# A change to a kernel

A Trainium2 kernel in raw Bass. Each change is traced through the code before it is run; then its result is given, and at the end why.

## The inputs

From the reference program:

~~~python
kernel_name = 'mk_xattn_seq_d2_seqx_r2_433d2f'
~~~

The reference program's inputs, by name, type and shape:

~~~text
x: float32 [4, 1024, 512]
ctx_1024: float32 [4, 1024, 512]
L0_xattn_Wq1: float32 [16, 512, 32]
L0_xattn_Wk1: float32 [16, 512, 32]
L0_xattn_Wv1: float32 [16, 512, 32]
L0_xattn_Wq2: float32 [16, 512, 32]
L0_xattn_Wk2: float32 [16, 512, 32]
L0_xattn_Wv2: float32 [16, 512, 32]
L0_xattn_ln1_g: float32 [512]
L0_xattn_ln1_b: float32 [512]
L0_xattn_ln2_g: float32 [512]
L0_xattn_ln2_b: float32 [512]
L0_xattn_ln3_g: float32 [512]
L0_xattn_ln3_b: float32 [512]
L0_xattn_fc1_w: float32 [512, 512]
L0_xattn_fc1_b: float32 [512]
L0_xattn_fc2_w: float32 [512, 512]
L0_xattn_fc2_b: float32 [512]
~~~

## The kernel

This version passes the check below. Parts that the changes do not touch are left out, as marked.

~~~python
from contextlib import ExitStack
from dataclasses import dataclass
import numpy as np
import concourse.bass as bass
from concourse import mybir
F32 = mybir.dt.float32
F32R = mybir.dt.float32r
ALU = mybir.AluOpType
ACT = mybir.ActivationFunctionType
AX = mybir.AxisListType
P = 128
B, S, D, H = 4, 1024, 512, 16
# ... lines 13 to 17 left out
HPG = P // DK
NG = H // HPG
GROUPS = B * NG
# ... lines 21 to 26 left out
def wait(eng, sem, value):
    if isinstance(value, int) and value <= 0:
        return
    eng.wait_ge(sem, value)
# ... lines 31 to 58 left out
def project(nc, stage, q_src, kv_src, key_mask, wq, wk, wv, sel, iota, scr):
    q_split, k_split, v_heads, len_mask = scr
    with ExitStack() as ctx:
# ... lines 62 to 69 left out
        keep = s.sb("keep", [P, S]) if key_mask is not None else None
# ... lines 71 to 105 left out
        def _(sp):
# ... lines 107 to 109 left out
            def load_source(b, kv):
                k = 2 * b + kv
                if kv and key_mask is not None:
# ... lines 113 to 236 left out
        def _(dve):
# ... lines 238 to 243 left out
            def split_source(b, kv):
                k = 2 * b + kv
                wait(dve, pj_done, BLOCKS * b if kv else BLOCKS * (b - 1) + 8)
                for h in range(NS):
                    cols = slice(h * HALF, (h + 1) * HALF)
                    dve.wait_ge(raw_in[h], 16 * (k + 1))
                    if kv and key_mask is not None:
# ... lines 251 to 306 left out
def attend(nc, stage, causal, ident, tri, scr, z_t, den, norm=None):
    q_split, k_split, v_heads, len_mask = scr
    HEADS = GROUPS * HPG
    RING = 4
    HALVES = 2
    E_BANKS = 3
    READY = 5 if norm else 3
# ... lines 314 to 327 left out
        whole = [(i, HALF, ((i, HALF, S),)) for i in range(4)]
# ... lines 329 to 336 left out
    FIRST = half_end[HALVES // 2 - 1]
    BASE = {20 + 5 * c: c for c in range(NC)} if norm else {}
# ... lines 339 to 345 left out
    with ExitStack() as ctx:
# ... lines 347 to 360 left out
        if norm:
# ... lines 362 to 379 left out
        v_in = [s.sem(f"v_in{i}") for i in range(RING)]
        mx_done = s.sem("mx_done")
        mx_read = s.sem("mx_read")
        turn_done, row_hi_done, row_lo_done = s.sem("turn_done"), s.sem("row_hi_done"), s.sem("row_lo_done")
        row_in = [s.sem(f"row_in{i}") for i in range(2)]
        et_done = s.sem("et_done")
        exp_done = s.sem("exp_done")
        cut_done = s.sem("cut_done")
        sum_done = s.sem("sum_done")
        av_done = s.sem("av_done")
        acc_copied = s.sem("acc_copied")
        z_out = [s.sem(f"z_out{i}") for i in range(2)]
        if norm:
            w_in, w_hi_done, w_lo_done = s.sem("w_in"), s.sem("w_hi_done"), s.sem("w_lo_done")
            norm_in, x_in, z_in = s.sem("norm_in"), [s.sem(f"x_in{i}") for i in range(2)], s.sem("z_in")
            den_in, den_turned, rden_done = s.sem("den_in"), s.sem("den_turned"), s.sem("rden_done")
            abs_done, keep0_done = s.sem("abs_done"), s.sem("keep0_done")
            abs1_done, keep1_done = s.sem("abs1_done"), s.sem("keep1_done")
            z_turned, zn_done, y_done = s.sem("z_turned"), s.sem("zn_done"), s.sem("y_done")
            stats_done, mv_done, ve_done = s.sem("stats_done"), s.sem("mv_done"), s.sem("ve_done")
            rstd_done, negated, offset_done = s.sem("rstd_done"), s.sem("negated"), s.sem("offset_done")
            xn_done, gained, x1_done = s.sem("xn_done"), s.sem("gained"), s.sem("x1_done")
            x1_turned, x1t_hi, x1t_lo = s.sem("x1_turned"), s.sem("x1t_hi"), s.sem("x1t_lo")
            x1_out = [s.sem(f"x1_out{i}") for i in range(2)]
        def beside(n, later):
            return BASE.get(n - later)
        def mx_order():
            def head(n, groups):
                for group in groups if n < HEADS else ():
                    yield tuple((n, j) for j in group)
            yield from head(0, EARLY)
            for n in range(HEADS):
                yield from head(n, LATE)
                yield from head(n + 1, EARLY)
        place, number, freed = {}, {}, {}
        last_in = [0, 0]
        for b, group in enumerate(mx_order()):
            for e, tile in enumerate(group):
                place[tile], number[tile], freed[tile] = (b % 2, e * HALF), len(number), last_in[b % 2]
            last_in[b % 2] = len(number)
        def scores(n, j, a, z):
            buffer, at = place[n, j]
            return mx[buffer][:, at + a:at + z]
        def bank_order():
# ... lines 424 to 437 stand in the diff
        def bank_of(*user):
            return et[user_number[user] % E_BANKS]
        def turned(n):
            return bank_of("row", n)[0:NC, 0:P]
        def weights(n, i, a, z):
            buffer, first = home(i)
            return pt[n % 2][buffer][:, a - first:z - first]
        block = s.block()
        @block.sync
        def _(sp):
            q_rows = [q_split[part, :, :].rearrange("(n k) s -> n k s", k=DK) for part in range(2)]
            k_rows = [k_split[part, :, :].rearrange("(n k) s -> n k s", k=DK) for part in range(2)]
            def load(n):
                u = n % RING
                wait(sp, et_done, NE * (n - 3))
                for r, part in enumerate((0, 0, 1)):
                    sp.dma_start(f32(kst[u][r * DK:(r + 1) * DK, :]), k_rows[part][n, :, :]).then_inc(qk_in[u], 16)
                for r, part in enumerate((0, 1, 0)):
                    sp.dma_start(f32(qst[u][r * DK:(r + 1) * DK, :]), q_rows[part][n, :, :]).then_inc(qk_in[u], 16)
                sp.dma_start(f32(kst[u][3 * DK:K_MAX, :]), len_mask[n, :].unsqueeze(0)).then_inc(qk_in[u], 16)
                wait(sp, av_done, HALVES * (n - 3))
                sp.dma_start(vst[u][:, :], v_heads[n, :, :]).then_inc(v_in[u], 16)
            def max_rows(n):
                sp.wait_ge(row_hi_done, n + 1)
                sp.dma_start(f32(qst[n % RING][K_MAX:K_MAX + 1, :]), f32(row_hi[n % 2][:, :])).then_inc(row_in[n % 2], 16)
                sp.wait_ge(row_lo_done, n + 1)
                sp.dma_start(f32(qst[n % RING][K_MAX + 1:K_EXP, :]), f32(row_lo[n % 2][:, :])).then_inc(row_in[n % 2], 16)
            def store(n):
                sp.wait_ge(acc_copied, n + 1)
                rows = z_t[n // H, n % H * DK:(n % H + 1) * DK, :].rearrange("d (r x) -> r d x", r=HPG)
# ... lines 468 to 481 stand in the diff
                if n == 12:
# ... lines 483 to 494 stand in the diff
                    sp.dma_start(norm.x1_rows[0, c * P:(c + 1) * P, :], x[c % 2][:, :]).then_inc(x1_out[c % 2], 16)
            for n in range(2):
                sp.wait_ge(q_ones, n + 1)
                sp.wait_ge(k_ones, n + 1)
                load(n)
                if causal and n == 0:
                    sp.dma_start(tri_sb[:, :], tri).then_inc(consts_in, 16)
            sp.wait_ge(q_ones, RING)
            sp.wait_ge(k_ones, RING)
            max_rows(0)
            for n in range(HEADS):
                if n + 2 < HEADS:
# ... lines 507 to 516 stand in the diff
                sp.wait_ge(z_out[i], 16 * (HPG + 1) * HEADS // 2)
                if norm:
                    sp.wait_ge(x1_out[i], 16 * NC // 2)
        @block.tensor
        def _(pe):
            def max_tiles(n, group):
                for j in group if n < HEADS else ():
                    if j == EARLY[0][0]:
                        pe.wait_ge(qk_in[n % RING], 7 * 16 * (n // RING + 1))
                    wait(pe, mx_read, freed[n, j])
                    for a, z in query_tile_blocks(j):
                        last = pe.matmul(scores(n, j, a, z), qst[n % RING][0:K_MAX, j * P:(j + 1) * P],
                                         kst[n % RING][0:K_MAX, a:z], start=True, stop=True)
                    last.then_inc(mx_done, 1)
            def bank_free(*user):
                number = user_number[user] - E_BANKS
                if number >= 0:
                    kind, k = users[number]
                    if kind == "row":
                        pe.wait_ge(row_lo_done, k + 1)
                    elif kind == "den":
                        pe.wait_ge(rden_done, 1)
                    elif kind == "z":
                        pe.wait_ge(zn_done, k + 1)
                    elif kind == "x1":
                        pe.wait_ge(x1t_lo, k + 1)
# ... lines 543 to 549 stand in the diff
                        last = pe.transpose(bank_of("den", 0)[:, c * H:(c + 1) * H], den_sb[:, row_block(c, True)], ident[0:H, 0:H])
                    last.then_inc(den_turned, 1)
                c = beside(n, 0)
                if c is not None:
                    pe.wait_ge(z_in, 16 * (c + 1))
                    bank_free("z", c)
# ... lines 556 to 562 stand in the diff
                    for d in range(ND):
                        last = pe.transpose(bank_of("x1", c)[:, d * P:(d + 1) * P], x[c % 2][:, d * P:(d + 1) * P], ident[:, :])
                    last.then_inc(x1_turned, 1)
            def turn_max(n):
                pe.wait_ge(mx_read, number[n, LATE[-1][-1]] + 1)
                bank_free("row", n)
                pe.transpose(turned(n), shift[n % 2][:, :], ident[:, :]).then_inc(turn_done, 1)
            def exp_block(n, k):
                if k == 0:
                    pe.wait_ge(row_in[n % 2], 32 * (n // 2 + 1))
                bank_free(n, k)
                at = 0
                for i, a, z in BLOCKS[k][2]:
                    last = pe.matmul(bank_of(n, k)[:, at:at + z - a], kst[n % RING][0:K_EXP, i * P:(i + 1) * P],
                                     qst[n % RING][0:K_EXP, a:z], start=True, stop=True)
                    at += z - a
                last.then_inc(et_done, 1)
            def quarters(at, lhs, rhs, present, start):
                last = None
                for r in range(HPG):
                    j = query_blocks(r)
                    halves = [a for a in range(2) if present(j[a])]
                    if not halves:
                        continue
                    lo, hi = halves[0], halves[-1]
                    blocks = rhs(j[lo] * P, (j[hi] + 1) * P).rearrange("p (j s) -> p j s", s=P)
                    dst = acc[r * DK:(r + 1) * DK, at + lo * P:at + (hi + 1) * P].rearrange("p (a s) -> p a s", s=P)
                    last = pe.matmul(dst, lhs, blocks[:, ::j[1] - j[0], :], start=start, stop=False,
                                     tile_position=(0, r * DK), skip_group_check=True)
                return last
            def sums(rhs, present):
                return quarters(2 * P, ones[:, :], rhs, present, False)
            def pair_sum(n, p):
                pe.wait_ge(sum_done, PAIRS * n + p + 1)
                sums(lambda a, z: weights(n, 2 * p, a, z), lambda j: j == 2 * p)
                return sums(lambda a, z: pair[n % 2][p][:, a:z], lambda j: j > 2 * p)
            def values(n, h):
                if h == 0:
                    pe.wait_ge(v_in[n % RING], 16 * (n // RING + 1))
                    wait(pe, acc_copied, n)
                pe.wait_ge(exp_done, NE * n + half_end[h])
                if causal:
                    pe.wait_ge(cut_done, NC * n + NC // HALVES * (h + 1))
                for i in TILES[h]:
                    last = quarters(0, vst[n % RING][:, i * DK:(i + 1) * DK], lambda a, z: weights(n, i, a, z),
                                    from_tile(i), i == 0)
                if causal:
                    for p in range(1, PAIRS) if h else range(1):
                        last = pair_sum(n, p)
                elif h == 0:
                    last = sums(lambda a, z: weights(n, 0, a, z), from_tile(0))
                else:
                    pe.wait_ge(sum_done, LINKS * (n + 1))
                    for c in range(2):
                        last = sums(lambda a, z: chain[n % 2][c][:, a:z], from_tile(0))
                last.then_inc(av_done, 1)
            def causal_head(n):
                max_tiles(n + 1, LATE[0])
                exp_block(n, 0)
                exp_block(n, 1)
                max_tiles(n + 1, LATE[1])
                exp_block(n, 2)
# ... lines 625 to 635 stand in the diff
                max_tiles(n + 2, EARLY[1])
                exp_block(n, 7)
                exp_block(n, 8)
                max_tiles(n + 2, EARLY[2])
                values(n, 0)
            def full_head(n):
                for x in range(4):
                    max_tiles(n + 1, LATE[x])
                    exp_block(n, 2 * x)
                    exp_block(n, 2 * x + 1)
                if n:
                    values(n - 1, 1)
                if n + 1 < HEADS:
                    turn_max(n + 1)
                for x in range(4):
                    max_tiles(n + 2, EARLY[x])
                    exp_block(n, 8 + 2 * x)
                    exp_block(n, 9 + 2 * x)
                values(n, 0)
            pe.wait_ge(ready, READY)
            for group in EARLY + LATE:
                max_tiles(0, group)
            turn_max(0)
            for group in EARLY:
                max_tiles(1, group)
            for n in range(HEADS):
                if causal:
                    causal_head(n)
                else:
                    full_head(n)
            values(HEADS - 1, 1)
        @block.scalar
        def _(act):
            def exps(n, k):
                m = NE * n + k
                buffer, at, parts = BLOCKS[k]
                width = sum(z - a for _, a, z in parts)
                if k == 0:
                    wait(act, av_done, HALVES * (n - 1))
                act.wait_ge(et_done, m + 1)
                act.activation(pt[n % 2][buffer][:, at:at + width], bank_of(n, k)[:, 0:width], ACT.Exp, scale=SCALE)\
                   .then_inc(exp_done, 1)
            def copy_acc(n):
                act.wait_ge(av_done, HALVES * (n + 1))
                wait(act, z_out[n % 2], 16 * (HPG + 1) * (n // 2))
                act.activation(acc_sb[n % 2][:, :], acc[:, :], ACT.Copy).then_inc(acc_copied, 1)
            def norm_ops(n, k):
                if k == 2 and beside(n, -1) is not None:
                    c = beside(n, -1)
                    act.wait_ge(x_in[c % 2], 16 * (c // 2 + 1))
                    wait(act, abs_done, c)
                    wait(act, abs1_done, c - 1)
                    act.activation(abs_out[:, :], x[c % 2][:, :], ACT.Abs, accum_out=abs_sum[c % 2][:, 0:1]).then_inc(abs_done, 1)
                if k == 2 and beside(n, 3) is not None:
                    c = beside(n, 3)
# ... lines 691 to 698 stand in the diff
                if k == 2 and beside(n, 5) is not None:
                    c = beside(n, 5)
                    act.wait_ge(x1_done, c + 1)
                    act.wait_ge(abs_done, min(NC, c + 2))
                    wait(act, abs1_done, c)
                    act.activation(abs_out[:, :], x[c % 2][:, :], ACT.Abs, accum_out=abs_sum[c % 2][:, 1:2]).then_inc(abs1_done, 1)
            act.wait_ge(ready, READY)
            for n in range(HEADS):
                for k in range(NE):
                    if k == half_end[0] and n:
                        copy_acc(n - 1)
                    if norm:
                        norm_ops(n, k)
                    exps(n, k)
            copy_acc(HEADS - 1)
        @block.gpsimd
        def _(pool):
            def cut(n, i):
                pool.wait_ge(exp_done, NE * n + written[i])
                part = weights(n, i, i * P, (i + 1) * P)
                pool.affine_select(out=part, in_=part, pattern=[[1, P]], compare_op=ALU.is_ge,
                                   fill=0.0, base=0, channel_multiplier=-1).then_inc(cut_done, 1)
            def add_pair(n, p):
                a = (2 * p + 1) * P
                pool.wait_ge(cut_done, NC * n + 1 + max(CUTS.index(2 * p), CUTS.index(2 * p + 1)))
                pool.wait_ge(exp_done, NE * n + max(written[2 * p], written[2 * p + 1]))
                pool.tensor_tensor(pair[n % 2][p][:, a:], weights(n, 2 * p, a, S), weights(n, 2 * p + 1, a, S),
                                   ALU.add).then_inc(sum_done, 1)
            def add_link(n, i):
                c = (i + 1) % 2
                first = CHAINS[c][1]
                pool.wait_ge(exp_done, NE * n + written[i])
                if i > first:
                    pool.wait_ge(sum_done, LINKS * n + i - 4)
                so_far = pt[n % 2][CHAINS[c][0]] if i == first else chain[n % 2][c]
                pool.tensor_tensor(chain[n % 2][c][:, :], so_far[:, :], pt[n % 2][i][:, :], ALU.add).then_inc(sum_done, 1)
            def norm_offset(c):
                i = c % 2
                pool.wait_ge(ve_done, c + 1)
                pool.tensor_tensor(rs[i][:, 1:2], rs[i][:, 0:1], neg_half[:, :], ALU.pow).then_inc(rstd_done, 1)
                pool.tensor_tensor(rs[i][:, 2:3], mv[i][:, 0:1], minus[:, :], ALU.mult).then_inc(negated, 1)
                pool.wait_ge(rstd_done, c + 1)
                pool.wait_ge(negated, c + 1)
                pool.tensor_tensor(rs[i][:, 3:4], rs[i][:, 2:3], rs[i][:, 1:2], ALU.mult).then_inc(offset_done, 1)
# ... lines 743 to 745 left out
                pool.wait_ge(xn_done, c + 1)
                pool.tensor_tensor(x[c % 2][:, :], x[c % 2][:, :], g_sb[:, :], ALU.mult).then_inc(gained, 1)
            def norm_shift(c):
                pool.wait_ge(gained, c + 1)
                pool.tensor_tensor(x[c % 2][:, :], x[c % 2][:, :], b_sb[:, :], ALU.add).then_inc(x1_done, 1)
            for i in range(RING):
                pool.memset(f32(kst[i][3 * DK:P, :]), 1.0).then_inc(k_ones, 1)
            pool.wait_ge(k_ones, RING)
            if norm:
                pool.wait_ge(ready, READY)
            for n in range(HEADS):
                if beside(n, 2) is not None:
                    norm_offset(beside(n, 2))
                if beside(n, 4) is not None:
                    norm_gain(beside(n, 4))
                if causal:
                    for i in TILES[0]:
                        cut(n, i)
                    add_pair(n, 0)
                    if beside(n, 4) is not None:
                        norm_shift(beside(n, 4))
                    for i in TILES[1]:
                        cut(n, i)
                    for p in range(1, PAIRS):
                        add_pair(n, p)
                else:
                    for i in range(3, NC):
                        add_link(n, i)
        @block.vector
        def _(dve):
            def reduce_tiles(n, group):
                for j in group if n < HEADS else ():
                    dve.wait_ge(mx_done, number[n, j] + 1)
                    out = shift[n % 2][:, j:j + 1]
                    if causal:
                        end = (j + 1) * P
                        dve.tensor_tensor_reduce(out=scores(n, j, 0, end), in0=scores(n, j, 0, end),
                                                 in1=tri_sb[:, S - end:S], scale=-1.0, scalar=3e38, op0=ALU.add,
                                                 op1=ALU.min, accum_out=out).then_inc(mx_read, 1)
                    else:
                        dve.tensor_reduce(out, scores(n, j, 0, S), AX.X, ALU.max, negate=True).then_inc(mx_read, 1)
            def max_rows(n):
                dve.wait_ge(turn_done, n + 1)
                wait(dve, row_in[n % 2], 32 * (n // 2))
                dve.tensor_copy(row_hi[n % 2][:, :], turned(n)).then_inc(row_hi_done, 1)
# ... lines 791 to 797 stand in the diff
                c = beside(n, 0)
                if c is not None:
                    if c == 0:
                        dve.wait_ge(rden_done, 1)
                    dve.wait_ge(z_turned, c + 1)
                    dve.tensor_tensor(z[:, :, :].rearrange("p d (e k) -> p (d e) k", k=DK),
                                      bank_of("z", c)[:, :].rearrange("p (h k) -> p h k", h=H),
                                      rden[:, c, :].unsqueeze(2).broadcast_to([P, H, DK]), ALU.mult).then_inc(zn_done, 1)
                c = beside(n, 1)
# ... lines 807 to 813 stand in the diff
                    dve.tensor_tensor(norm.src[1][:, :, cols], bank_of("x1", c)[:, :].rearrange("p (t s) -> p t s", t=ND),
                                      f32(norm.src[0][:, :, cols]), ALU.subtract).then_inc(x1t_lo, 1)
            def norm_late(n):
                if n == 10:
                    dve.wait_ge(w_in, 16 * ND)
                    dve.tensor_copy(norm.w_hi[:, :, :], w_raw[:, :, :]).then_inc(w_hi_done, 1)
                if n in (11, 12, 13, 14):
                    d = n - 11
                    dve.wait_ge(w_hi_done, 1)
                    dve.tensor_tensor(norm.w_lo[:, d, :], w_raw[:, d, :], f32(norm.w_hi[:, d, :]), ALU.subtract).then_inc(w_lo_done, 1)
                c = beside(n, 0)
                if c is not None:
                    dve.wait_ge(abs_done, c + 1)
                    dve.tensor_scalar(norm.keep0[:, c, :], abs_sum[c % 2][:, 0:1], 0.0, None, ALU.is_gt).then_inc(keep0_done, 1)
                    dve.wait_ge(keep0_done, c + 1)
                    dve.wait_ge(zn_done, c + 1)
                    dve.scalar_tensor_tensor(x[c % 2][:, :], z[:, :, :].rearrange("p d s -> p (d s)"), norm.keep0[:, c, :],
                                             x[c % 2][:, :], ALU.mult, ALU.add).then_inc(y_done, 1)
                c = beside(n, 1)
                if c is not None:
                    i = c % 2
                    dve.wait_ge(stats_done, c + 1)
                    dve.bn_aggr(mv[i][:, :], stats[i][:, :]).then_inc(mv_done, 1)
                    dve.wait_ge(mv_done, c + 1)
                    dve.tensor_scalar(rs[i][:, 0:1], mv[i][:, 1:2], EPS, None, ALU.add).then_inc(ve_done, 1)
                c = beside(n, 5)
                if c is not None:
                    dve.wait_ge(abs1_done, c + 1)
                    dve.tensor_scalar(norm.keep1[:, c, :], abs_sum[c % 2][:, 1:2], 0.0, None, ALU.is_gt).then_inc(keep1_done, 1)
            for i in range(RING):
                dve.memset(f32(qst[i][3 * DK:P, :]), 1.0).then_inc(q_ones, 1)
            for i in range(2):
                dve.memset(shift[i][:, :], 0.0).then_inc(ready, 1)
            dve.memset(ones[:, :], 1.0).then_inc(ready, 1)
            if norm:
                dve.memset(neg_half[:, :], -0.5).then_inc(ready, 1)
                dve.memset(minus[:, :], -1.0).then_inc(ready, 1)
            dve.wait_ge(ready, READY)
            if causal:
                dve.wait_ge(consts_in, 16)
            for group in EARLY + LATE:
                reduce_tiles(0, group)
            max_rows(0)
            for group in EARLY:
                reduce_tiles(1, group)
# ... lines 859 to 868 stand in the diff
                    norm_late(n)
@dataclass
class FirstBatch:
    x_rows: object
    x1_rows: object
    key_mask: object
    keep0: object
    keep1: object
    g_row: object
    b_row: object
    wq: object
    src: list
    w_hi: object
    w_lo: object
def row_block(c, causal):
    r, a = (min(c, NC - 1 - c), c // HPG) if causal else (c % HPG, c // HPG)
    return slice((2 * r + a) * P, (2 * r + a + 1) * P)
def batches(eng, run):
    for b in range(B):
        run(b)
def tile_before(b, c, back):
    if c >= back:
        return b, c - back
    return None if isinstance(b, int) and b == 0 else (b - 1, c - back + NC)
def tile_after(b, c, ahead):
    if c + ahead < NC:
        return b, c + ahead
    return None if isinstance(b, int) and b == B - 1 else (b + 1, c + ahead - NC)
def norm_project(nc, stage, ident, first, z_t, den, kv_src, wk, wv, sel, iota, scr):
    q_split, k_split, v_heads, len_mask = scr
    x_rows, x1_rows, keep0, keep1, g_row, b_row = (
        first.x_rows, first.x1_rows, first.keep0, first.keep1, first.g_row, first.b_row)
    with ExitStack() as ctx:
        s = Space(nc, ctx, stage)
        R, RZ = 8, 4
        STEPS = 12
        BLOCKS = 2 * STEPS
        weights = (wk, wv)
        w_hi = [first.w_hi] + [s.sb(f"w_hi{i}", [P, ND, D], F32R) for i in range(1, 3)]
        w_lo = [first.w_lo] + [s.sb(f"w_lo{i}", [P, ND, D], F32R) for i in range(1, 3)]
        raw = [s.sb(f"raw{h}", [P, ND, HALF]) for h in range(NS)]
        src = [first.src, [s.sb(f"src1{t}", [P, ND, S], F32R) for t in ("hi", "lo")]]
        st = [[s.sb(f"stage{i}{t}", [P, S], F32R) for t in ("hi", "lo")] for i in range(2)]
        vb = s.sb("v_batch", [P, H, NC * DK])
# ... lines 913 to 949 left out
        z_in = [s.sem(f"z_in{i}") for i in range(RZ)]
# ... lines 951 to 953 left out
        z_turned, zn_done, y_done = s.sem("z_turned"), s.sem("zn_done"), s.sem("y_done")
# ... lines 955 to 961 left out
        def _(sp):
            def load_w(i):
                sp.dma_start(w_raw[i], weights[i].rearrange("(t p) n -> p t n", p=P)).then_inc(w_in[i], 16)
            def load_tile(b, c):
                n = NC * (b - 1) + c
                if n >= R:
                    sp.wait_ge(x1_out[n % R], 16 * (n // R))
                    sp.wait_ge(x1_turned, n - R + 1)
                    sp.wait_ge(abs1_done, n - R + 1)
                sp.dma_start(x[n % R][:, :], x_rows[b, c * P:(c + 1) * P, :]).then_inc(x_in[n % R], 16)
                wait(sp, y_done, n - RZ + 1)
                sp.dma_start(z[n % RZ][:, :, :], z_t[b, :, row_block(c, True)].rearrange("(g p) s -> p g s", p=P))\
                  .then_inc(z_in[n % RZ], 16)
# ... lines 975 to 995 left out
            def step(b, j):
# ... lines 997 to 1006 left out
                if j + 2 < NC:
                    load_tile(b + 1, j + 2)
                if j >= 10 and b + 2 < B:
                    load_tile(b + 2, j - 10)
# ... lines 1011 to 1014 left out
            load_tile(1, 0)
# ... lines 1016 to 1021 left out
            load_tile(1, 1)
# ... lines 1023 to 1035 left out
        def _(pe):
            def turn_den():
                pe.wait_ge(den_in, 16)
                for c in range(NC):
                    last = pe.transpose(e0[0][:, c * B * H:(c + 1) * B * H], den_sb[:, row_block(c, True)],
                                        ident[0:B * H, 0:B * H])
                last.then_inc(den_turned, 1)
            def turn_z(b, c):
                n = NC * (b - 1) + c
                pe.wait_ge(z_in[n % RZ], 16 * (n // RZ + 1))
# ... lines 1046 to 1074 left out
            def feature_block(b, which, g, h):
                if which:
                    pe.wait_ge(split, 2 * b + h + 1)
                    if b == 0:
                        pe.wait_ge(w_split, 1)
                elif b:
                    pe.wait_ge(x1t_lo, NC * (b - 1) + 4 * h + 4)
                k = 8 * which + 2 * g + h
                bank_free(b, k)
                for n, (wt, xt) in enumerate(TERMS):
                    for d in range(ND):
                        last = pe.matmul(pj[k % 4][:, :], (w_hi, w_lo)[wt][which][:, d, g * P:(g + 1) * P],
                                         src[which][xt][:, d, h * HALF:(h + 1) * HALF],
                                         start=(n == 0 and d == 0), stop=(n == 2 and d == ND - 1))
                last.then_inc(pj_done, 1)
            def value_block(b, c):
                if b == 0:
                    pe.wait_ge(w_split, 2)
                k = 16 + c
                bank_free(b, k)
                for n, (xt, wt) in enumerate(TERMS):
                    for d in range(ND):
                        last = pe.matmul(pj[k % 4][:, :], src[1][xt][:, d, c * P:(c + 1) * P], (w_hi, w_lo)[wt][2][:, d, :],
                                         start=(n == 0 and d == 0), stop=(n == 2 and d == ND - 1))
                last.then_inc(pj_done, 1)
            def energies0(b, g):
                if g == 0:
                    pe.wait_ge(q0_done, 2 * NG * (b + 1))
                    pe.wait_ge(rden_done, 1)
                    wait(pe, counted, NS * b)
                pe.wait_ge(lo_done, 16 * b + 8 + 2 * g + 2)
                for h in range(NS):
                    for n, (qt, kt) in enumerate(TERMS):
                        last = pe.matmul(e0[h][0:DK, :], q0[qt][:, g, :], st[g % 2][kt][:, h * HALF:(h + 1) * HALF],
                                         start=(g == 0 and n == 0), stop=(g == NG - 1 and n == 2))
                last.then_inc(e0_done, 1)
            def step(b, j):
                if b + 1 < B and 1 <= j <= NC:
                    turn_z(b + 1, j - 1)
                if b + 1 < B and j >= 4:
                    turn_x1(b + 1, j - 4)
                if b + 1 < B and j == 9:
                    turn_keep(b + 1, 0)
                if j < 2 * NG:
# ... lines 1119 to 1124 stand in the diff
                else:
                    value_block(b, 2 * (j - 2 * NG))
                    if j == 2 * NG:
                        energies0(b, NG - 1)
                    value_block(b, 2 * (j - 2 * NG) + 1)
# ... lines 1130 to 1136 stand in the diff
                    step(b, j)
        @block.scalar
        def _(act):
            def abs_x(b, c):
                n = NC * (b - 1) + c
                act.wait_ge(x_in[n % R], 16 * (n // R + 1))
                wait(act, abs_done, n)
                wait(act, abs1_done, NC * (b - 1) + max(0, c - 2))
                act.activation(abs_out[:, :], x[n % R][:, :], ACT.Abs, accum_out=abs_sum[n % R][:, 0:1]).then_inc(abs_done, 1)
            def normalize(b, c):
                n = NC * (b - 1) + c
                act.wait_ge(offset_done, n + 1)
                act.activation(x[n % R][:, :], x[n % R][:, :], ACT.Identity, scale=rs[n % R][:, 1:2], bias=rs[n % R][:, 3:4])\
                   .then_inc(xn_done, 1)
            def abs_x1(b, c):
                n = NC * (b - 1) + c
                act.wait_ge(x1_done, n + 1)
                wait(act, abs1_done, n)
                act.wait_ge(abs_done, NC * (b - 1) + min(NC, c + 3))
                act.activation(abs_out[:, :], x[n % R][:, :], ACT.Abs, accum_out=abs_sum[n % R][:, 1:2]).then_inc(abs1_done, 1)
            def turned_hi(b, c):
                n = NC * (b - 1) + c
                act.wait_ge(x1_turned, n + 1)
                if c == 0:
                    act.wait_ge(pj_done, BLOCKS * (b - 1) + 8)
                act.activation(src[0][0][:, :, c * P:(c + 1) * P], turned[:, :].rearrange("p (t s) -> p t s", t=ND), ACT.Copy)\
                   .then_inc(x1t_hi, 1)
            def copy_keep(b, h):
                act.wait_ge(keep_turned, NS * b + h + 1)
                wait(act, masked[h], ND * b)
                act.activation(keep[h][:, :], z_rows[:, :], ACT.Copy).then_inc(keep_copied, 1)
            def first_half(b, which, g, h):
                k = 8 * which + 2 * g + h
                if h == 0:
                    wait(act, staged_out[g % 2], 32 * (NG * b + 2 * which + g // 2))
                    if which and g >= 2:
                        act.wait_ge(e0_done, NG * b + g - 1)
                    elif which:
                        act.wait_ge(q0_done, 2 * (NG * b + g + 3))
                    elif g >= 2:
                        act.wait_ge(q0_done, 2 * (NG * b + g - 1))
                    else:
                        wait(act, e0_done, NG * b + g - 1)
                act.wait_ge(pj_done, BLOCKS * b + k + 1)
# ... lines 1181 to 1252 left out
        def _(dve):
# ... lines 1254 to 1278 left out
            def residual(b, c):
# ... lines 1280 to 1286 left out
                dve.scalar_tensor_tensor(x[n % R][:, :], zn, keep0[:, NC * b + c, :], x[n % R][:, :], ALU.mult, ALU.add).then_inc(y_done, 1)
            def moments(b, c):
                n = NC * (b - 1) + c
                i = n % R
                dve.wait_ge(y_done, n + 1)
# ... lines 1292 to 1362 left out
def mlp(nc, stage, ident, x1_rows, z_t, den, keep0, keep1, gains, w1, b1, w2, b2, x3_rows):
    with ExitStack() as ctx:
# ... lines 1365 to 1377 left out
        x1 = [s.sb(f"x1{i}", [P, D]) for i in range(R)]
# ... lines 1379 to 1400 left out
        y_done, stats_done, mv_done, ve_done, rstd_done, centred, xn_done, norm_done = (
            [s.sem(f"{n}{k}") for k in range(2)] for n in
            ("y_done", "stats_done", "mv_done", "ve_done", "rstd_done", "centred", "xn_done", "norm_done"))
# ... lines 1404 to 1422 left out
        def _(sp):
            def load(b, h, t):
                c = R * h + t
                wait(sp, y_done[0], number(b, h, t) - R + 1)
                sp.dma_start(x1[t][:, :], x1_rows[b, c * P:(c + 1) * P, :]).then_inc(xz_in[t], 16)
                sp.dma_start(z[t][:, :, :], z_t[b, :, row_block(c, False)].rearrange("(g p) s -> p g s", p=P))\
# ... lines 1429 to 1443 left out
            def load_norm(k):
                for tile, row in ((gain[k], gains[2 * k]), (shift[k], gains[2 * k + 1])):
                    sp.dma_start(tile[:, :], row.partition_broadcast(P)).then_inc(norm_in[k], 16)
# ... lines 1447 to 1466 left out
        def _(dve):
# ... lines 1468 to 1475 left out
            def scale2(b, h, t):
                n = number(b, h, t)
                dve.wait_ge(z_turned, n + 1)
                wait(dve, y_done[0], n - R + 1)
# ... lines 1480 to 1482 left out
            def sum3(b, h, t):
# ... lines 1484 to 1486 left out
                dve.scalar_tensor_tensor(y[1][t][:, :], down[t % 2][:, :], keep0[:, n, :], x2[R * h + t][:, :],
                                         ALU.mult, ALU.add).then_inc(y_done[1], 1)
            def stats_of(k, b, h, t):
                dve.wait_ge(y_done[k], number(b, h, t) + 1)
# ... lines 1491 to 1584 left out
        def _(pool):
# ... lines 1586 to 1588 left out
            def sum2(b, h, t):
# ... lines 1590 to 1593 left out
                pool.tensor_tensor(y[0][t][:, :], zn[t][:, :], x1[t][:, :], ALU.add).then_inc(y_done[0], 1)
            def add_shift(k, b, h, t):
                n = number(b, h, t)
                pool.wait_ge(xn_done[k], n + 1)
                if k == 0:
                    wait(pool, y_done[1], n - 2 * R + 1)
# ... lines 1600 to 1690 left out
        def _(pe):
            def turn_den():
                pe.wait_ge(den_in, 16)
                for c in range(NC):
                    last = pe.transpose(up[0][:, c * B * H:(c + 1) * B * H], den_sb[:, row_block(c, False)],
                                        ident[0:B * H, 0:B * H])
                last.then_inc(den_turned, 1)
# ... lines 1698 to 1728 left out
            def down_hi(b, h, t):
# ... lines 1730 to 1732 left out
                wait(pe, y_done[1], number(b, h, t) - 1)
# ... lines 1734 to 1766 left out
            turn_den()
# ... lines 1768 to 2002 left out
def build(nc, x, xt, ctx_rows, ctxt, wq1, wk1, wv1, wq2, wk2, wv2, g1, s1, g2, s2, g3, s3, w1, b1, w2, b2,
# ... lines 2004 to 2008 left out
    z_t, den = scratch("z_t", [B, D, S]), scratch("den", [B * H, S])
# ... lines 2010 to 2012 left out
    with ExitStack() as ctx:
# ... lines 2014 to 2023 left out
        with ExitStack() as kept:
# ... lines 2025 to 2028 left out
            attend(nc, "self", True, ident_sb, tri, scr, z_t, den, first)
            norm_project(nc, "proj2", ident_sb, first, z_t, den, ctxt, wk2, wv2, sel, iota, scr)
        attend(nc, "cross", False, ident_sb, tri, scr, z_t, den)
        mlp(nc, "mlp", ident_sb, x1_rows, z_t, den, keep0, keep1, (g2, s2, g3, s3), w1, b1, w2, b2, x3_rows)
# ... lines 2033 to 2066 left out
~~~

## The check

Each version is built for the chip and then run in the instruction-level simulator with its race detector on. The run must end, and the outputs must be finite and agree with the reference within bounds. A version can fail by a data race, a semaphore race, a deadlock, NaN or inf, wrong values, a read of memory that it has not written, or a refusal by the build. The simulator fills memory that was never written with NaN and refuses most reads of bytes that still belong to an earlier tile.

## Change 1, to the kernel above

~~~diff
--- before.py
+++ after.py
@@ -424,14 +424,14 @@
             yield "row", 0
             for n in range(HEADS):
                 for k in range(NE):
-                    if k == FIRST and n + 1 < HEADS:
-                        yield "row", n + 1
-                    if k == FIRST and norm and n == 18:
+                    if k == FIRST and norm and n == 19:
                         yield "den", 0
                     if k == FIRST and beside(n, 0) is not None:
                         yield "z", beside(n, 0)
-                    if k == FIRST and beside(n, 5) is not None:
-                        yield "x1", beside(n, 5)
+                    if k == FIRST and beside(n, 7) is not None:
+                        yield "x1", beside(n, 7)
+                    if k == FIRST and n + 1 < HEADS:
+                        yield "row", n + 1
                     yield n, k
         users = list(bank_order())
         user_number = {user: i for i, user in enumerate(users)}
@@ -468,14 +468,15 @@
                 for r in range(HPG):
                     sp.dma_start(rows[r, :, :], acc_sb[n % 2][r * DK:(r + 1) * DK, 0:2 * P]).then_inc(z_out[n % 2], 16)
                 sp.dma_start(den[n, :].rearrange("(r x) -> r x", r=HPG), acc_sb[n % 2][0:P:DK, 2 * P:]).then_inc(z_out[n % 2], 16)
-            def load_tile(c):
+            def load_z(c):
+                wait(sp, y_done, c)
+                sp.dma_start(z[:, :, :], z_t[0, :, row_block(c, True)].rearrange("(g p) s -> p g s", p=P)).then_inc(z_in, 16)
+            def load_x(c):
                 if c >= 2:
                     sp.wait_ge(x1_out[c % 2], 16 * (c // 2))
                     sp.wait_ge(x1_turned, c - 1)
                     sp.wait_ge(abs1_done, c - 1)
                 sp.dma_start(x[c % 2][:, :], norm.x_rows[0, c * P:(c + 1) * P, :]).then_inc(x_in[c % 2], 16)
-                wait(sp, y_done, c)
-                sp.dma_start(z[:, :, :], z_t[0, :, row_block(c, True)].rearrange("(g p) s -> p g s", p=P)).then_inc(z_in, 16)
             def norm_rows(n):
                 if 4 <= n < 8:
                     sp.dma_start(w_raw[:, n - 4, :], norm.wq[(n - 4) * P:(n - 3) * P, :]).then_inc(w_in, 16)
@@ -483,12 +484,14 @@
                     sp.dma_start(g_sb[:, :], norm.g_row.partition_broadcast(P)).then_inc(norm_in, 16)
                 if n == 14:
                     sp.dma_start(b_sb[:, :], norm.b_row.partition_broadcast(P)).then_inc(norm_in, 16)
-                if n == 17:
+                if n == 18:
                     for i in range(2):
                         sp.wait_ge(z_out[i], 16 * (HPG + 1) * H // 2)
                     sp.dma_start(den_sb[:, :], den[0:H, :]).then_inc(den_in, 16)
+                if beside(n, -1) is not None:
+                    load_z(beside(n, -1))
                 if beside(n, -2) is not None:
-                    load_tile(beside(n, -2))
+                    load_x(beside(n, -2))
                 if beside(n, 6) is not None:
                     c = beside(n, 6)
                     sp.wait_ge(x1_done, c + 1)
@@ -507,10 +510,10 @@
                     load(n + 2)
                 if n >= 2:
                     store(n - 2)
+                if norm:
+                    norm_rows(n)
                 if n + 1 < HEADS:
                     max_rows(n + 1)
-                if norm:
-                    norm_rows(n)
             store(HEADS - 2)
             store(HEADS - 1)
             for i in range(2):
@@ -543,7 +546,7 @@
                     else:
                         pe.wait_ge(exp_done, NE * kind + k + 1)
             def turn_norm(n):
-                if norm and n == 18:
+                if norm and n == 19:
                     pe.wait_ge(den_in, 16)
                     bank_free("den", 0)
                     for c in range(NC):
@@ -556,7 +559,7 @@
                     for d in range(ND):
                         last = pe.transpose(bank_of("z", c)[:, d * P:(d + 1) * P], z[:, d, :], ident[:, :])
                     last.then_inc(z_turned, 1)
-                c = beside(n, 5)
+                c = beside(n, 7)
                 if c is not None:
                     pe.wait_ge(x1_done, c + 1)
                     bank_free("x1", c)
@@ -625,11 +628,11 @@
                 exp_block(n, 3)
                 max_tiles(n + 1, LATE[2])
                 exp_block(n, 4)
+                turn_norm(n)
                 if n:
                     values(n - 1, 1)
                 if n + 1 < HEADS:
                     turn_max(n + 1)
-                turn_norm(n)
                 max_tiles(n + 2, EARLY[0])
                 exp_block(n, 5)
                 exp_block(n, 6)
@@ -691,8 +694,8 @@
                     act.wait_ge(offset_done, c + 1)
                     act.activation(x[c % 2][:, :], x[c % 2][:, :], ACT.Identity, scale=rs[c % 2][:, 1:2], bias=rs[c % 2][:, 3:4])\
                        .then_inc(xn_done, 1)
-                if k == FIRST and beside(n, 5) is not None:
-                    c = beside(n, 5)
+                if k == FIRST and beside(n, 7) is not None:
+                    c = beside(n, 7)
                     act.wait_ge(x1_turned, c + 1)
                     act.activation(norm.src[0][:, :, c * P:(c + 1) * P], bank_of("x1", c)[:, :].rearrange("p (t s) -> p t s", t=ND),
                                    ACT.Copy).then_inc(x1t_hi, 1)
@@ -791,7 +794,7 @@
                 dve.wait_ge(row_hi_done, n + 1)
                 dve.tensor_tensor(row_lo[n % 2][:, :], turned(n), f32(row_hi[n % 2][:, :]), ALU.subtract).then_inc(row_lo_done, 1)
             def norm_early(n):
-                if n == 18:
+                if n == 19:
                     dve.wait_ge(den_turned, 1)
                     dve.reciprocal(rden[:, :, :], bank_of("den", 0)[:, 0:NC * H].rearrange("p (c h) -> p c h", c=NC))\
                        .then_inc(rden_done, 1)
@@ -807,7 +810,7 @@
                 if c is not None:
                     dve.wait_ge(y_done, c + 1)
                     dve.bn_stats(stats[c % 2][:, :], x[c % 2][:, :]).then_inc(stats_done, 1)
-                c = beside(n, 5)
+                c = beside(n, 7)
                 if c is not None:
                     dve.wait_ge(x1t_hi, c + 1)
                     cols = slice(c * P, (c + 1) * P)
@@ -859,10 +862,10 @@
             for n in range(HEADS):
                 for group in LATE:
                     reduce_tiles(n + 1, group)
+                if norm:
+                    norm_early(n)
                 if n + 1 < HEADS:
                     max_rows(n + 1)
-                if norm:
-                    norm_early(n)
                 for group in EARLY:
                     reduce_tiles(n + 2, group)
                 if norm:
@@ -1119,6 +1122,7 @@
                     for h in range(NS):
                         feature_block(b, j // NG, j % NG, h)
                         if b == 0 and j == 0 and h == 0:
+                            turn_den()
                             turn_keep(0, 1)
                     if j > NG:
                         energies0(b, j - NG - 1)
@@ -1130,7 +1134,6 @@
                 if b + 1 < B and j == STEPS - 1:
                     turn_keep(b + 1, 1)
             pe.wait_ge(ready, 2)
-            turn_den()
             turn_keep(0, 0)
             for b in range(B):
                 for j in range(STEPS):
~~~

### Trace

1. Hunks in order.
 - Bank order (`users`, `et` banks): den moves to head 19, x1 to `beside(n, 7)`, and `row n+1` now follows den/z/x1.
 - SP `load_tile` splits into `load_z` (z, `z_in`, `y_done`) and `load_x` (x, `x_in`, `x1_out`, `x1_turned`, `abs1_done`).
 - SP `norm_rows`: den load goes to n 18, z load to `beside(n,-1)`, x load stays at `beside(n,-2)`.
 - SP loop: `norm_rows(n)` goes before `max_rows(n + 1)`.
 - PE `turn_norm`: den at 19, x1 at 7 later, and the call moves before `values(n - 1, 1)` and `turn_max`.
 - ACT `x1t_hi` and DVE den/x1 get the same shifts; DVE `norm_early` goes before `max_rows`.
 - `norm_project` PE: `turn_den()` moves into step (0,0), after the first feature block; it writes `e0[0]`.

2. Ranges. HEADS is 64 and NC is 8, so BASE holds 20, 25, ..., 55. Per tile c: `load_x` at 18+5c, `load_z` at 19+5c, z turn at 20+5c, x1 store at 26+5c, x1 turn at 27+5c. The last are 61 and 62 for c=7, both below 64. den at 19 meets no z, and z (residue 0) never shares a head with x1 (residue 2). No tile is lost.

3. Does the bank list match PE issue order? FIRST is `half_end[0]`. The unchanged code calls `turn_max` between exp blocks 4 and 5, so the list requires FIRST = 5. New PE order: block 4, `turn_norm` (den, z, x1), `values`, `turn_max`, block 5. New list: (n,4), den|z|x1, row n+1, (n,5). They agree. `values` uses `acc`, not `et`.

4. Bank releases with three banks, head 20: z follows (20,2), row 21 follows (20,3), (20,5) follows (20,4), (20,6) follows z through `zn_done`, and (20,7) follows row through `row_lo_done`. DVE at head 20 runs LATE reductions, `norm_early` (zn), then `max_rows(21)`. zn needs `z_turned` and `rden_done`, both issued before block 6 on PE. At head 19, (19,6) waits `rden_done`, given by DVE's norm_early(19). No cycle here. Two engines share no bank early, because each reuse waits for its last reader.

5. Can x1 deadlock at head 27? DVE `norm_early(27)` waits `x1t_hi` 1, and only then runs `max_rows(28)`. ACT at k=5 first does `copy_acc(26)`, which waits `av_done` 54, then the x1 copy. PE issues `turn_norm(27)`, then `values(26, 1)`, which makes that 54, so nothing PE must wait for sits behind DVE. `values(26,1)` needs head 26's exps, cuts and pair sums; Pool at 26 has no norm work (residues 2 and 4 only). `copy_acc(26)` also needs `z_out[0]` at 13 heads: store(24), issued in SP iteration 26 before `max_rows(27)`, which head 27's block 0 has already needed.
 - `turn_max(28)` waits `mx_read` for LATE tiles, reduced by DVE before `norm_early`. (27,6) waits `x1t_lo`, which follows `x1t_hi`. The circle closes nowhere.
 - `pe.wait_ge(x1_done, c + 1)` is met by Pool's `norm_shift` at head 24.

6. SP now blocks `max_rows(n+1)` behind `norm_rows(n)`. Can it wait for PE head n+1 or later?
 - `load_x(2)` at n=28 waits `x1_turned` 1, from PE head 27. Also in iteration 28, store(26) has waited for `acc_copied` 27, and that copy follows `values(26,1)`, issued after the head 27 turn. So the turn is already passed.
 - `abs1_done` 1 comes from ACT head 25, `x1_out[0]` 16 from SP iteration 26.
 - For c=7, n=53: tile 5 is turned at 52, stored at 51. Same spacing.
 - `load_z(c)` waits `y_done` c, from DVE `norm_late(15+5c)`, four heads earlier.
 - The x1 store at 26 waits `x1_done` from Pool at 24. No hang.

7. Buffers. x[c%2] was read for tile c-2 by the transpose, the abs pass and the outgoing DMA; the three waits in `load_x` cover them. z has `zn` and y as last users, and `wait(sp, y_done, c)` covers tile c-1. `z_in` has one load in flight, since the next waits for a y that itself depends on the previous load. ACT's abs at 19+5c waits `x_in[c % 2]`, from `load_x` one iteration before. The delay of the x1 turn leaves x unmodified: tile c+2's load is held by `x1_turned`.

8. The z_out wait moves from n=17 to n=18. Iteration 18 issues store(16) first, and that also increments `z_out[0]`. Could `sp.wait_ge(z_out[i], 16 * (HPG + 1) * H // 2)` be met by head 16's increments while head 14's are missing? The Trainium skill warns that two DMAs sharing a semaphore can fill each other's count. store(16) first waits `acc_copied` 17, and `copy_acc(16)` waits `z_out[0]` for 16*(HPG+1)*8, which is the full count of heads 0, 2, ..., 14. So the value was already complete before store(16) was issued, and SP is ordered behind it. `z_out[1]` has exactly heads 1 to 15; store(17) comes in iteration 19. The suspicion closes.
 - `load_z(0)` is at 19, behind this wait in SP order, so z_t of batch 0 is landed. `load_x(0)` at 18 reads x rows, not z_t.
 - den_sb is loaded at 18 and turned at 19 after `den_in` 16.

9. DVE order change. `row_hi`/`row_lo` still wait `turn_done` and `row_in`. The shift columns for n+2 EARLY are written after `max_rows(n+1)`, whose turn follows turn_max(n) on PE, so the reader of that buffer is done. bn_stats at 21+5c waits `y_done` from head 20+5c. `rden` is read only after `rden_done`.

10. `turn_den` in `norm_project`. `feature_block(0, 0, 0, 0)` has which=0 and b=0, so neither printed `split` nor `x1t_lo` wait applies; its operands `first.src` and `w_hi[0]` come from the earlier stage. It writes `pj[0]`, not `e0[0]`. `turn_den` still waits `den_in`, and the first writer after it, `energies0(0, 0)`, comes at j=5 or later and waits `rden_done`. The bodies of `turn_keep` and `bank_free`, and the DVE position of the reciprocal, are left out; a hang would need `turn_keep(0, 0)` or the first block to wait on DVE work behind `rden`, which no printed line shows.

11. All x1 work finishes by head 62: `x1t_lo` 8 on DVE, `x1_out` stores at 61, with the final `x1_out` waits kept. No operand changed shape or engine, so no build rule is newly touched.

12. Weighing: no certain fault was found. The riskiest access is the den and z_t read after a wait that store(16) could have blurred; `wait(act, z_out[n % 2], 16 * (HPG + 1) * (n // 2))` in `copy_acc` closes it. The tightest possible cycle, DVE waiting on ACT behind `values(n - 1, 1)`, is closed by PE issuing those values without needing DVE's later work. The remaining doubt is the unseen part of `norm_project`. The forecast is a pass.

Verdict before the run: it passes the check (chance of passing: 86 in 100).

### Result

The version passed the check. It also gave the right result on a Trainium2 chip.

## Why change 1 passed

A near version failed with a data race:

~~~text
RaceCondition: Single-core race (core 0)
READ(z_t) without proper synchronization with prior op WRITE(z_t) that updates self_z_out0 to 576, but this READ only waited on self_z_out0 >= 560. Both are SDMA packets (numbered per (queue, engine) ring, over the whole run, in the order their producers registered them): prior is packets on HWDGE queue of SP (qSPDynamicHW) engines 0,1,2,3,4,5,6,7,8,9,10,11,12,13,14,15 (#357 on engine 0); current is packets on HWDGE queue of SP (qSPDynamicHW) engines 0,1,2,3,4,5,6,7,8,9,10,11,12,13,14,15 (#377 on engine 0): the two DMAs spray these bytes over their engines differently (or the simulator does no [cut]
[cut]
~~~

From that version to this one:

~~~diff
--- before.py
+++ after.py
@@ -489,6 +489,6 @@
                         sp.wait_ge(z_out[i], 16 * (HPG + 1) * H // 2)
                     sp.dma_start(den_sb[:, :], den[0:H, :]).then_inc(den_in, 16)
-                if beside(n, -3) is not None:
-                    load_z(beside(n, -3))
+                if beside(n, -1) is not None:
+                    load_z(beside(n, -1))
                 if beside(n, -2) is not None:
                     load_x(beside(n, -2))
~~~

The riskiest point is the first z load. `load_z(0)` reads `z_t[0, :, row_block(c, True)]`, which holds rows from all 16 heads of batch 0, so head 14's and head 15's stores must have landed.

Each `store` adds 16 * (HPG + 1) = 80 to its `z_out`, so the eight even heads make 640. In the passing version `beside(n, -1)` gives c = 0 at n = 19. At n = 18, SP has already executed `sp.wait_ge(z_out[i], 16 * (HPG + 1) * H // 2)`, which is 640 for both semaphores.

With `beside(n, -3)`, the near version issues that load at n = 17, before the wait. By then `store(14)` has only shown `copy_acc(14)`'s wait: 80 * 7 = 560. The message matches: the write raising `self_z_out0` to 576 is the first DMA of head 14's store, and the read "only waited on self_z_out0 >= 560". The message is cut, but the diff moves only `load_z`, and every later trip of it comes after the wait for 640 at n = 18, so the reader is `load_z(0)`.

The rule comes from the DMA skill page: being on one queue does not order a DMA after an earlier one; only the full completion count does. The code supplies the counts. Before the change, `load_tile(0)` at n = 18 stood behind the same wait at n = 17.

The trace in hindsight. The forecast was right. Step 8 decided it: it placed `load_z(0)` at 19 "behind this wait in SP order", and showed through `copy_acc(16)` that `store(16)`'s increments cannot stand in for head 14's. The recount agrees: 80 * 8 = 640. 

The pass settles, for the simulator, the deadlock questions of steps 4 to 6. Step 10 rested on left-out bodies (`turn_keep`, `bank_free`, the place of the reciprocal). The run met no hang or race there, and the chip result was also right.

To carry over. When a DMA load is moved earlier or later in a queue's loop, find the iteration of its first trip and check that the full completion count of every store it reads is waited for before the load is issued there, since queue order alone does not order the two DMAs.
